# A change to a kernel

A Trainium2 kernel in Tile for eight cores. Each change is traced through the code before it is run; then its result is given, and at the end why.

## The kernel

This version passes the check below. Lines that stand in the diff are not repeated here, as marked.

~~~python
import ml_dtypes
import numpy as np
import concourse.bass as bass
from concourse import mybir
from concourse.kernels.custom_comms.mesh import tile_mesh_allgather_device
from contextlib import ExitStack
BF = mybir.dt.bfloat16
F32 = mybir.dt.float32
AF = mybir.ActivationFunctionType
OP = mybir.AluOpType
AX = mybir.AxisListType
D, H, DH = 256, 16, 16
S, SQ, CTX = 1024, 512, 77
NE, FF = 8, 1024
I32 = mybir.dt.int32
PSUM = bass.MemoryType.PSUM
CHUNKS = ((0, 256), (256, 256))
def input_shard_spec():
    return {
        "x": (("core_a", "core_b"), None, None),
        "ctx_1024": (("core_a", "core_b"), None, None),
    }
def _tables():
    il = np.arange(128)
    q = np.zeros((128, SQ))
    kown = np.zeros((128, SQ))
    koth = np.zeros((2, 128, SQ))
    for j in range(4):
        for qb in range(4):
            sl = slice(128 * qb, 128 * qb + 128)
            q[32 * j + 16 + qb, sl] = 1
            q[32 * j + 20 + qb, sl] = 1
            q[32 * j + 24 + qb, sl] = il
            for lb in range(4):
                kl = slice(128 * lb, 128 * lb + 128)
                for tab, dist in ((kown, lb - qb), (koth[0], lb + 4 - qb), (koth[1], lb - 4 - qb)):
                    s = np.sign(dist)
                    tab[32 * j + 16 + qb, kl] = -4 * 128 * abs(dist)
                    tab[32 * j + 20 + qb, kl] = -4 * s * il
                    tab[32 * j + 24 + qb, kl] = 4 * s
        kown[32 * j + 28 : 32 * j + 30] = 1
        koth[:, 32 * j + 28 : 32 * j + 30] = 1
    slope = np.zeros((128, 4))
    for t in range(4):
        for j in range(4):
            slope[32 * j + 16 : 32 * j + 28, t] = 0.5 ** (4 * t + j)
            slope[32 * j + 28 : 32 * j + 32, t] = 1
    dist = np.abs(il[:, None] - il[None, :]).astype(np.float32)
    selb = np.zeros((128, 128))
    for j in range(4):
        selb[32 * j + 16, 32 * j : 32 * j + 32] = 1
    return q, kown, koth, slope, dist, selb
def kernel(tc, ins, outs):
    nc = tc.nc
    ins = {k: v[:] for k, v in ins.items()}
    out = outs[0][:].rearrange("b s d -> (b s) d")
    bf = lambda a: np.ascontiguousarray(a).astype(ml_dtypes.bfloat16)
    tq, tko, tkx, tslope, tdist, tselb = _tables()
    c_id = nc.inline_tensor(bf(np.eye(128)), name="c_id")
    c_q = nc.inline_tensor(bf(tq), name="c_q")
# ... lines 61 to 67 stand in the diff
    def sync(a, b):
        tc.add_manual_dep(a.ins, b.ins.name, mybir.DependencyInfo(mybir.DependencyClass.Sync, mybir.DependencyReason.DATA), reason="order")
    with ExitStack() as es:
        cst = es.enter_context(tc.tile_pool(name="cst", bufs=1))
        wk = es.enter_context(tc.tile_pool(name="wk", bufs=2))
        pp = es.enter_context(tc.tile_pool(name="pp", bufs=8))
        ps2 = es.enter_context(tc.tile_pool(name="ps2", bufs=3, space=PSUM))
        ps1 = es.enter_context(tc.tile_pool(name="ps1", bufs=1, space=PSUM))
        def C(shape, dt, name):
            return cst.tile(shape, dt, name=name)
        def big(shape, dt, name):
# ... lines 79 to 111 stand in the diff
        vaug = C([128, 8, H, 32], BF, "vaug")
        nc.gpsimd.memset(wqT[:, :, :, 16:32], 0.0)
# ... lines 114 to 151 stand in the diff
                nc.tensor.transpose(p[:, 128 * i : 128 * i + 128], wqkv[:, i, 128 * c : 128 * c + 128], ident[:])
            pv = p[:].rearrange("p (h w e) -> p h w e", h=H, w=3)
# ... lines 154 to 232 stand in the diff
            for c in range(2):
                nc.gpsimd.tensor_copy(wop[:, c, :, :, 0:16], woutr[:, c, :].rearrange("p (t j e) -> p t j e", t=4, j=4))
            for t in range(4):
                p = pt([128, 256], BF, "wT2")
# ... lines 237 to 252 stand in the diff
            wvec = C([128, 2], F32, "wvec")
            for lw, rw, dst in ((xw["Wk"], xw["Wq"], mT), (xw["Wv"], xWoT, nT)):
                p = pt([128, 2, D], F32, "mp")
                for a in range(2):
# ... lines 257 to 262 stand in the diff
                    nc.tensor.matmul(p[:, a : a + 1], xw["Wk"][:, c, 128 * a : 128 * a + 128], bqc(c), start=c == 0, stop=c == 1)
            for a in range(2):
                for c in range(2):
# ... lines 266 to 290 stand in the diff
            if chain[0] is not None:
                nosync(insts[0], chain[0])
            chain[0] = insts[-1]
        def attention(q0, Q, hooks):
            nk = 512 // Q
            nb = 8 // nk
            batches = [(t, b) for t in range(4) for b in range(nb)]
            live = {}
            accs = {}
            def scores(n):
                t, b = batches[n]
                sps = [big([128, 2, nk, Q], F32, "sp") for _ in range(2)]
                mm = []
                for kk in range(nk):
                    kb = b * nk + kk
                    for j in range(4):
                        r = 32 * j
                        mm.append(nc.tensor.matmul(sps[j // 2][:, j % 2, kk, :], kT[r : r + 32, t, kb // 4, 128 * (kb % 4) : 128 * (kb % 4) + 128], qT[r : r + 32, t, q0 : q0 + Q], start=True, stop=True, skip_group_check=True))
                pe_block(mm)
                live[n] = sps
            def exps(n):
                t, b = batches[n]
                out = []
                for pr, sp in enumerate(live[n]):
                    pe = pp.tile([128, 2, nk, Q], BF, name="pe")
                    a = nc.scalar.activation(pe[:], sp[:], AF.Exp, scale=0.25)
                    for kk in range(nk):
                        kb = b * nk + kk
                        o = 128 * kb - q0
                        if 0 <= o < Q:
                            h0 = 4 * t + 2 * pr
                            nc.gpsimd.tensor_tensor(pe[:, :, kk, o : o + 128], pe[:, :, kk, o : o + 128], ex[:, h0 : h0 + 2, :], OP.mult)
                    out.append(pe)
                live[n] = out
                return a
            def pv(n):
                t, b = batches[n]
                if b == 0:
                    accs[t] = ps1.tile([128, Q], F32, name="acc", tag="acc")
                acc = accs[t]
                pes = live.pop(n)
                mm = []
                for kk in range(nk):
                    kb = b * nk + kk
                    for j in range(4):
                        mm.append(nc.tensor.matmul(acc[32 * j : 32 * j + 32, :], vaug[:, kb, 4 * t + j, :], pes[j // 2][:, j % 2, kk, :], start=kb == 0, stop=kb == 7, skip_group_check=True))
                pe_block(mm)
                if b == nb - 1:
                    finish(t)
            def finish(t):
                acc = accs.pop(t)
                oraw = wk.tile([128, Q], BF, name="oraw")
                nc.vector.tensor_copy(oraw[:], acc[:])
                lb = pt([128, Q], F32, "lb")
                nc.tensor.matmul(lb[:], selb[:], oraw[:], start=True, stop=True)
                rl = wk.tile([128, Q], F32, name="rl")
                nc.vector.tensor_scalar(rl[:], lb[:], 1e-30, 0.0, OP.subtract, OP.max)
                nc.vector.reciprocal(rl[:], rl[:])
                nc.vector.tensor_tensor(attT[:, t, q0 : q0 + Q], oraw[:], rl[:], OP.mult)
            scores(0)
            for n in range(len(batches)):
                if n + 1 < len(batches):
                    scores(n + 1)
                a = exps(n)
                if n >= 1:
                    pv(n - 1)
                for f in hooks.get(n, ()):
                    f(a)
            pv(len(batches) - 1)
# ... lines 360 to 379 stand in the diff
                nm = wk.tile([128, 1], F32, name="nm")
                nc.vector.tensor_reduce(nm[:], p[:], AX.X, OP.max)
                nc.vector.tensor_scalar(nm[:], nm[:], -1.0 / 16, None, OP.mult)
                px = wk.tile([128, CTX], BF, name="px")
                ls = wk.tile([128, 1], F32, name="ls")
# ... lines 385 to 404 stand in the diff
                nc.vector.tensor_tensor(lg[:], p[:], brb[:], OP.add)
                m8 = wk.tile([128, 8], F32, name="m8")
                nc.vector.max(m8[:], lg[:])
                nm = wk.tile([128, 1], F32, name="nm2")
                nc.vector.tensor_scalar(nm[:], m8[:, 0:1], -1.0, None, OP.mult)
                ee = wk.tile([128, NE], F32, name="ee")
                nc.scalar.activation(ee[:], lg[:], AF.Exp, bias=nm[:])
                s2 = wk.tile([128, 1], F32, name="s2")
                nc.vector.scalar_tensor_tensor(wm[:, tt, :], lg[:], m8[:, 1:2], ee[:], OP.is_ge, OP.mult, accum_out=s2[:])
# ... lines 414 to 446 stand in the diff
            every = C([128, 8, nt * D], BF, "every%d" % k)
            nc.vector.tensor_copy(mine[:], res[:, q0 // 128 : q0 // 128 + nt, :].rearrange("p t d -> p (t d)"))
            tile_mesh_allgather_device(tc, every[:], mine[:], "R p f -> S p R f", replica_groups=[list(range(8))])
            o = out.rearrange("(r t p) d -> p r t d", r=8, p=128)
            for r in range(8):
# ... lines 452 to 473 stand in the diff
~~~

## The check

Each version is built for the chip and then run in the instruction-level simulator with its race detector on. The run must end, and the outputs must be finite and agree with the reference within bounds. A version can fail by a data race, a semaphore race, a deadlock, NaN or inf, wrong values, a read of memory that it has not written, or a refusal by the build. The simulator fills memory that was never written with NaN and refuses most reads of bytes that still belong to an earlier tile. Tile gives a tile its slot at its first write; tiles of one tag take their slots in the order in which the code first writes them, while other ready work may be reordered; a deadlock over slots is found when the kernel is built. The race detector takes semaphore waits and drains, with what follows from them, as order. Queue order serves between TensorE's matmuls and transposes, except in the row-tile case below; on another engine it does not order a compute instruction's write after an earlier compute instruction's read, whatever the distance. It also counts as data races, when nothing orders them, two engines on one PSUM bank and 32-partition quadrant, reads included; two matmuls from different row tiles of one tiling mode into one bank and quadrant; and two Pool instructions in which different Q7 cores both read or both write the same 16 partitions, the cores being counted from each operand's start partition. A wait on an engine's compute instruction covers its earlier compute instructions. Most reads of SBUF or PSUM bytes last written under another tensor's name are refused, padding included.

## Change 1, to the kernel above

~~~diff
--- before.py
+++ after.py
@@ -61,7 +61,6 @@
     c_ko = nc.inline_tensor(bf(tko), name="c_ko")
     c_kx = nc.inline_tensor(bf(tkx), name="c_kx")
     c_sl = nc.inline_tensor(tslope.astype(np.float32), name="c_sl")
-    c_dist = nc.inline_tensor(tdist, name="c_dist")
     c_selb = nc.inline_tensor(bf(tselb), name="c_selb")
     def nosync(a, b):
         tc.add_manual_dep(a.ins, b.ins.name, mybir.DependencyInfo(mybir.DependencyClass.NoSync, mybir.DependencyReason.DATA), reason="order")
@@ -79,33 +78,40 @@
             return ps2.tile(shape, dt, name=name, tag="sp")
         def pt(shape, dt, name):
             return ps1.tile(shape, dt, name=name, tag="ps1")
+        def order(insts):
+            for a, b in zip(insts, insts[1:]):
+                nosync(b, a)
+        xt = C([128, 8, D], BF, "xt")
+        wqkv = C([128, 6, D], BF, "wqkv")
+        ident = C([128, 128], BF, "ident")
+        qtab = C([128, SQ], BF, "qtab")
+        ktab = C([128, 2, SQ], BF, "ktab")
+        slope = C([128, 4], F32, "slope")
+        x = ins["x"]
         half = nc.sync.snap(nc.sync.partition_id() % 2)
-        xt = C([128, 8, D], BF, "xt")
-        x = ins["x"]
-        nc.sync.dma_start(xt[:, 0:4, :], x[0, bass.ds(half * 512, 512), :].rearrange("(t p) d -> p t d", p=128))
-        wqkv = C([128, 6, D], BF, "wqkv")
-        nc.scalar.dma_start(wqkv[:], ins["L0_attn_qkv_w"].rearrange("(i p) d -> p i d", p=128))
-        nc.sync.dma_start(xt[:, 4:8, :], x[0, bass.ds((1 - half) * 512, 512), :].rearrange("(t p) d -> p t d", p=128))
-        ident = C([128, 128], BF, "ident")
-        nc.scalar.dma_start(ident[:], c_id[:])
+        order([
+            nc.sync.dma_start(xt[:, 0:4, :], x[0, bass.ds(half * 512, 512), :].rearrange("(t p) d -> p t d", p=128)),
+            nc.sync.dma_start(xt[:, 4:8, :], x[0, bass.ds((1 - half) * 512, 512), :].rearrange("(t p) d -> p t d", p=128)),
+            nc.sync.dma_start(ktab[:, 1, :], c_kx[bass.ds(half, 1)].rearrange("o p s -> p (o s)")),
+        ])
+        order([
+            nc.scalar.dma_start(ident[:], c_id[:]),
+            nc.scalar.dma_start(wqkv[:], ins["L0_attn_qkv_w"].rearrange("(i p) d -> p i d", p=128)),
+            nc.scalar.dma_start(qtab[:], c_q[:]),
+            nc.scalar.dma_start(ktab[:, 0, :], c_ko[:]),
+        ])
+        rq = C([128, 128], BF, "rq")
+        nc.vector.memset(rq[0:32, :], 0.0)
+        qb = ins["L0_attn_qkv_b"].rearrange("(t j w e) -> t j w e", t=4, j=4, w=3)
+        disti = C([128, 128], I32, "disti")
         dist = C([128, 128], F32, "dist")
-        nc.gpsimd.dma_start(dist[:], c_dist[:])
-        qtab = C([128, SQ], BF, "qtab")
-        nc.scalar.dma_start(qtab[:], c_q[:])
-        ktab = C([128, 2, SQ], BF, "ktab")
-        nc.scalar.dma_start(ktab[:, 0, :], c_ko[:])
-        nc.sync.dma_start(ktab[:, 1, :], c_kx[bass.ds(half, 1)].rearrange("o p s -> p (o s)"))
-        slope = C([128, 4], F32, "slope")
-        nc.gpsimd.dma_start(slope[:], c_sl[:])
-        rows = C([128, 128], BF, "rows")
-        nc.vector.memset(rows[:], 0.0)
-        qb = ins["L0_attn_qkv_b"].rearrange("(t j w e) -> t j w e", t=4, j=4, w=3)
-        nc.gpsimd.dma_start(rows[70:74, :].rearrange("t (j e) -> t j e", j=4)[:, :, 0:16], qb[:, :, 0, :])
-        nc.gpsimd.dma_start(rows[0:64, :], ins["L0_ffn_b1"].rearrange("e (c f) -> (e c) f", f=128))
-        for i, n in enumerate(("L0_xattn_bq", "L0_xattn_bk", "L0_xattn_bv")):
-            nc.gpsimd.dma_start(rows[64 + 2 * i : 66 + 2 * i, :], ins[n].rearrange("(c f) -> c f", f=128))
-        bvb = C([128, H, DH], BF, "bvb")
-        nc.sync.dma_start(bvb[:], ins["L0_attn_qkv_b"].rearrange("(h w e) -> h w e", h=H, w=3)[:, 2, :].partition_broadcast(128))
+        order([
+            nc.gpsimd.iota(disti[:], [[1, 128]], base=0, channel_multiplier=-1),
+            nc.gpsimd.dma_start(rq[0:4, :].rearrange("t (j e) -> t j e", j=4)[:, :, 0:16], qb[:, :, 0, :]),
+            nc.gpsimd.dma_start(slope[:], c_sl[:]),
+            nc.gpsimd.dma_start(rq[4:8, :].rearrange("t (j e) -> t j e", j=4)[:, :, 0:16], qb[:, :, 2, :]),
+        ])
+        nc.vector.scalar_tensor_tensor(dist[:], disti[:], -1.0, disti[:], OP.mult, OP.max)
         wqT = C([128, 2, H, 32], BF, "wqT")
         wkT = C([128, 2, H, 32], BF, "wkT")
         wvT = C([128, 2, H, DH], BF, "wvT")
@@ -114,38 +120,39 @@
         nc.gpsimd.memset(wkT[:, :, :, 16:32], 0.0)
         nc.gpsimd.memset(vaug[:, :, :, 16:32], 1.0)
         def rsqrt(mv, n, tag):
-            v = wk.tile([128, n], F32, name=tag + "v", tag="rs_v")
-            y = wk.tile([128, n], F32, name=tag + "y", tag="rs_y")
-            a = wk.tile([128, n], F32, name=tag + "a", tag="rs_a")
-            u = wk.tile([128, n], F32, name=tag + "u", tag="rs_u")
+            v = wk.tile([128, n], F32, name=tag + "v", tag="rs_v", bufs=4)
+            y = wk.tile([128, n], F32, name=tag + "y", tag="rs_y", bufs=4)
+            a = wk.tile([128, n], F32, name=tag + "a", tag="rs_a", bufs=4)
+            u = wk.tile([128, n], F32, name=tag + "u", tag="rs_u", bufs=4)
             nc.vector.tensor_scalar(v[:], mv[:, :, 1], 1e-5, None, OP.add)
-            nc.vector.tensor_scalar(y[:].bitcast(I32), v[:].bitcast(I32), 1, None, OP.logical_shift_right)
-            nc.vector.tensor_scalar(y[:].bitcast(I32), y[:].bitcast(I32), -1.0, 1597463007.0, OP.mult, OP.add)
+            nc.vector.tensor_scalar(y[:].bitcast(I32), v[:].bitcast(I32), -0.5, 1597463007.0, OP.mult, OP.add)
             nc.vector.tensor_scalar(a[:], v[:], -0.5, None, OP.mult)
             for _ in range(3):
                 nc.vector.tensor_tensor(u[:], y[:], y[:], OP.mult)
                 nc.vector.tensor_tensor(u[:], u[:], a[:], OP.mult)
                 nc.vector.scalar_tensor_tensor(y[:], u[:], 1.5, y[:], OP.add, OP.mult)
             return y
-        def layernorm(src, n, dstT, name, xn=None):
-            st = wk.tile([128, n, 6], F32, name=name + "_st", tag="ln_st")
-            mv = wk.tile([128, n, 2], F32, name=name + "_mv", tag="ln_mv")
+        def layernorm(src, n, dstT, name, neng=None, eveng=None, ps=None):
+            st = wk.tile([128, n, 6], F32, name=name + "_st", tag="ln_st", bufs=4)
+            mv = wk.tile([128, n, 2], F32, name=name + "_mv", tag="ln_mv", bufs=4)
             for i in range(n):
                 nc.vector.bn_stats(st[:, i, :], src(i))
+            for i in range(n):
                 nc.vector.bn_aggr(mv[:, i, :], st[:, i, :])
             rs = rsqrt(mv, n, name)
-            if xn is None:
-                xn = wk.tile([128, n, D], BF, name=name + "_xn", tag="ln_xn")
-            p = big([128, 2, n * 128], BF, name + "_T")
+            xn = wk.tile([128, n, D], BF, name=name + "_xn", tag="ln_xn", bufs=4)
+            p = (ps or big)([128, 2, n * 128], BF, name + "_T")
             for i in range(n):
-                nc.vector.tensor_scalar(xn[:, i, :], src(i), mv[:, i, 0:1], rs[:, i : i + 1], OP.subtract, OP.mult)
+                (neng or nc.vector).tensor_scalar(xn[:, i, :], src(i), mv[:, i, 0:1], rs[:, i : i + 1], OP.subtract, OP.mult)
                 for c in range(2):
                     nc.tensor.transpose(p[:, c, 128 * i : 128 * i + 128], xn[:, i, 128 * c : 128 * c + 128], ident[:])
-            nc.vector.tensor_copy(dstT, p[:])
+            (eveng or nc.vector.tensor_copy)(dstT, p[:])
             return xn
         ex = C([128, H, 128], BF, "ex")
-        for h in range(H):
-            nc.scalar.activation(ex[:, h, :], dist[:], AF.Exp, scale=-(0.5**h))
+        def ex_heads(t):
+            for h in range(4 * t, 4 * t + 4):
+                nc.scalar.activation(ex[:, h, :], dist[:], AF.Exp, scale=-(0.5**h))
+        ex_heads(0)
         for c in range(2):
             p = big([128, 6 * 128], BF, "wT")
             for i in range(6):
@@ -154,79 +161,95 @@
             nc.scalar.copy(wqT[:, c, :, 0:16], pv[:, :, 0, :])
             nc.scalar.copy(wkT[:, c, :, 0:16], pv[:, :, 1, :])
             nc.scalar.copy(wvT[:, c], pv[:, :, 2, :])
-        cols = C([128, 128], F32, "cols")
-        colsb = C([128, 128], BF, "colsb")
-        p = big([128, 128], BF, "rowsT")
-        nc.tensor.transpose(p[:], rows[:], ident[:])
-        nc.scalar.copy(cols[:], p[:])
-        nc.scalar.copy(colsb[:], p[:])
-        b1c = lambda e, f: cols[:, e * 8 + f : e * 8 + f + 1]
-        bqc = lambda c: colsb[:, 64 + c : 65 + c]
-        bkc = lambda c: colsb[:, 66 + c : 67 + c]
-        bvc = lambda c: colsb[:, 68 + c : 69 + c]
-        qbc = lambda t: cols[:, 70 + t : 71 + t]
+        qcol = C([128, 4], F32, "qcol")
+        vcolb = C([128, 4], BF, "vcolb")
+        p = pt([128, 32], BF, "rqT")
+        nc.tensor.transpose(p[:], rq[0:32, :], ident[0:32, 0:32])
+        nc.scalar.copy(qcol[:], p[:, 0:4])
+        nc.scalar.copy(vcolb[:], p[:, 4:8])
         qT = C([128, 4, SQ], BF, "qT")
         kT = C([128, 4, 2, 512], BF, "kT")
         xnT = C([128, 2, S], BF, "xnT")
-        def prep_q(t):
-            p = big([128, 512], F32, "qp")
-            for c in range(2):
-                nc.tensor.matmul(p[:], wqT[:, c, 4 * t : 4 * t + 4, :].rearrange("p h e -> p (h e)"), xnT[:, c, 0:512], start=c == 0, stop=c == 1)
-            nc.vector.scalar_tensor_tensor(qT[:, t, :], p[:], qbc(t), qtab[:], OP.add, OP.add)
-        def prep_k(t, hf):
-            p = big([128, 512], F32, "kp")
-            for c in range(2):
-                nc.tensor.matmul(p[:], wkT[:, c, 4 * t : 4 * t + 4, :].rearrange("p h e -> p (h e)"), xnT[:, c, 512 * hf : 512 * hf + 512], start=c == 0, stop=c == 1)
-            nc.vector.scalar_tensor_tensor(kT[:, t, hf, :], ktab[:, hf, :], slope[:, t : t + 1], p[:], OP.mult, OP.add)
-        def prep_v(kb):
-            p = big([128, 2, 256], F32, "vp")
+        def prep_q(t, lo=0, n=512, ps=None):
+            p = (ps or pt)([128, n], F32, "qp")
+            for c in range(2):
+                nc.tensor.matmul(p[:], wqT[:, c, 4 * t : 4 * t + 4, :].rearrange("p h e -> p (h e)"), xnT[:, c, lo : lo + n], start=c == 0, stop=c == 1)
+            nc.vector.scalar_tensor_tensor(qT[:, t, lo : lo + n], p[:], qcol[:, t : t + 1], qtab[:, lo : lo + n], OP.add, OP.add)
+        def prep_k(t, hf, lo=0, n=512, ps=None):
+            p = (ps or pt)([128, n], F32, "kp")
+            for c in range(2):
+                nc.tensor.matmul(p[:], wkT[:, c, 4 * t : 4 * t + 4, :].rearrange("p h e -> p (h e)"), xnT[:, c, 512 * hf + lo : 512 * hf + lo + n], start=c == 0, stop=c == 1)
+            nc.vector.scalar_tensor_tensor(kT[:, t, hf, lo : lo + n], ktab[:, hf, lo : lo + n], slope[:, t : t + 1], p[:], OP.mult, OP.add)
+        def prep_v(kb, ps=None):
+            p = (ps or pt)([128, 2, 256], F32, "vp")
             for i in range(2):
                 for c in range(2):
                     nc.tensor.matmul(p[:, i, :], xnT[:, c, 128 * (kb + i) : 128 * (kb + i) + 128], wvT[:, c].rearrange("p h e -> p (h e)"), start=c == 0, stop=c == 1)
-            for i in range(2):
-                nc.vector.tensor_tensor(vaug[:, kb + i, :, 0:16], p[:, i, :].rearrange("p (h e) -> p h e", h=H), bvb[:], OP.add)
-        layernorm(lambda i: xt[:, i, :], 4, xnT[:, :, 0:512], "ln1a")
-        prep_q(0)
-        prep_k(0, 0)
-        layernorm(lambda i: xt[:, 4 + i, :], 4, xnT[:, :, 512:1024], "ln1b")
-        prep_k(0, 1)
+            nc.vector.tensor_copy(vaug[:, kb : kb + 2, :, 0:16], p[:].rearrange("p i (h e) -> p i h e", h=H))
+        layernorm(lambda i: xt[:, i, :], 2, xnT[:, :, 0:256], "ln1a")
+        prep_q(0, 0, 256, big)
+        prep_k(0, 0, 0, 256, big)
+        layernorm(lambda i: xt[:, 2 + i, :], 2, xnT[:, :, 256:512], "ln1b")
+        prep_k(0, 0, 256, 256)
         prep_v(0)
-        def bcast(src, name, n=128, eng=nc.gpsimd):
-            t = C([n, src.shape[-1]], BF, name)
-            eng.dma_start(t[:], src.partition_broadcast(n))
-            return t
+        layernorm(lambda i: xt[:, 4 + i, :], 2, xnT[:, :, 512:768], "ln1c", neng=nc.gpsimd, ps=pt)
+        layernorm(lambda i: xt[:, 6 + i, :], 2, xnT[:, :, 768:1024], "ln1d", neng=nc.gpsimd, ps=pt)
+        rows = C([128, 128], BF, "rows")
+        nc.vector.memset(rows[:], 0.0)
         selb = C([128, 128], BF, "selb")
-        nc.gpsimd.dma_start(selb[:], c_selb[:])
-        outbb = bcast(ins["L0_attn_out_b"], "outbb")
-        brb = bcast(ins["L0_ffn_b_router"], "brb")
-        bo1 = bcast(ins["L0_xattn_bo"], "bo1", n=1)
+        outb1 = C([1, D], BF, "outb1")
+        brb = C([128, NE], BF, "brb")
+        bo1 = C([1, D], BF, "bo1")
         woutr = C([128, 2, D], BF, "woutr")
-        nc.gpsimd.dma_start(woutr[:], ins["L0_attn_out_w"].rearrange("(c p) d -> p c d", p=128))
-        xw = {}
-        for n in ("Wq", "Wk", "Wv", "Wo"):
-            xw[n] = C([128, 2, D], BF, "x" + n)
-            nc.gpsimd.dma_start(xw[n][:], ins["L0_xattn_" + n].rearrange("(c p) d -> p c d", p=128))
+        xw = {n: C([128, 2, D], BF, "x" + n) for n in ("Wq", "Wk", "Wv", "Wo")}
         ctxr = C([CTX, D], BF, "ctxr")
-        nc.gpsimd.dma_start(ctxr[:], ins["ctx_1024"][0])
         wrt = C([128, 2, NE], BF, "wrt")
-        nc.gpsimd.dma_start(wrt[:], ins["L0_ffn_W_router"].rearrange("(c p) e -> p c e", p=128))
         b2t = C([NE, D], BF, "b2t")
-        nc.gpsimd.dma_start(b2t[:], ins["L0_ffn_b2"])
         ones1 = C([1, 128], BF, "ones1")
         nc.gpsimd.memset(ones1[:], 1.0)
         w1 = C([128, NE, 2, FF], BF, "w1")
         w2 = C([128, NE, 8, D], BF, "w2")
-        def load_experts(after):
+        def late_loads(after):
+            ld = [
+                (selb[:], c_selb[:]),
+                (woutr[:], ins["L0_attn_out_w"].rearrange("(c p) d -> p c d", p=128)),
+                (xw["Wo"][:], ins["L0_xattn_Wo"].rearrange("(c p) d -> p c d", p=128)),
+                (ctxr[:], ins["ctx_1024"][0]),
+                (xw["Wk"][:], ins["L0_xattn_Wk"].rearrange("(c p) d -> p c d", p=128)),
+                (xw["Wq"][:], ins["L0_xattn_Wq"].rearrange("(c p) d -> p c d", p=128)),
+                (xw["Wv"][:], ins["L0_xattn_Wv"].rearrange("(c p) d -> p c d", p=128)),
+                (rows[0:64, :], ins["L0_ffn_b1"].rearrange("e (c f) -> (e c) f", f=128)),
+            ]
+            ld += [(rows[64 + 2 * i : 66 + 2 * i, :], ins["L0_xattn_" + n].rearrange("(c f) -> c f", f=128)) for i, n in enumerate(("bq", "bk", "bv"))]
+            ld += [
+                (outb1[:], ins["L0_attn_out_b"].partition_broadcast(1)),
+                (bo1[:], ins["L0_xattn_bo"].partition_broadcast(1)),
+                (brb[:], ins["L0_ffn_b_router"].partition_broadcast(128)),
+                (wrt[:], ins["L0_ffn_W_router"].rearrange("(c p) e -> p c e", p=128)),
+                (b2t[:], ins["L0_ffn_b2"]),
+            ]
             for e in range(NE):
-                a = nc.sync.dma_start(w1[:, e], ins["L0_ffn_W1"][e].rearrange("(c p) f -> p c f", p=128))
-                nc.sync.dma_start(w2[:, e], ins["L0_ffn_W2"][e].rearrange("(c p) d -> p c d", p=128))
-                if e == 0:
-                    sync(a, after)
+                ld.append((w1[:, e], ins["L0_ffn_W1"][e].rearrange("(c p) f -> p c f", p=128)))
+                ld.append((w2[:, e], ins["L0_ffn_W2"][e].rearrange("(c p) d -> p c d", p=128)))
+            prev = None
+            for d, s in ld:
+                a = nc.sync.dma_start(d, s)
+                sync(a, after)
+                if prev is not None:
+                    nosync(a, prev)
+                prev = a
         woT = C([128, 4, 2, 128], BF, "woT")
         xWoT = C([128, 2, D], BF, "xWoT")
         gT = C([128, 2, CTX], BF, "gT")
         kbr = C([1, CTX], BF, "kbr")
         vo = C([CTX, D], BF, "vo")
+        outr = C([1, D], BF, "outr")
+        cols = C([128, 72], F32, "cols")
+        colsb = C([128, 72], BF, "colsb")
+        b1c = lambda e, f: cols[:, e * 8 + f : e * 8 + f + 1]
+        bqc = lambda c: colsb[:, 64 + c : 65 + c]
+        bkc = lambda c: colsb[:, 66 + c : 67 + c]
+        bvc = lambda c: colsb[:, 68 + c : 69 + c]
         def late_weights():
             wop = C([128, 2, 4, 4, 32], BF, "wop")
             nc.gpsimd.memset(wop[:], 0.0)
@@ -237,16 +260,29 @@
                 for i in range(2):
                     nc.tensor.transpose(p[:, 128 * i : 128 * i + 128], wop[:, i, t].rearrange("p j e -> p (j e)"), ident[:])
                 nc.vector.tensor_copy(woT[:, t].rearrange("p c o -> p (c o)"), p[:])
+                yield
+            p = pt([1, D], F32, "obp")
+            for t in range(4):
+                nc.tensor.matmul(p[:], vcolb[:, t : t + 1], woT[:, t].rearrange("p c o -> p (c o)"), start=t == 0, stop=t == 3)
+            nc.vector.tensor_tensor(outr[:], p[:], outb1[:], OP.add)
+            yield
+            p = pt([128, 128], BF, "rowsT")
+            nc.tensor.transpose(p[:], rows[:], ident[:])
+            nc.vector.tensor_copy(cols[:], p[:, 0:72])
+            nc.vector.tensor_copy(colsb[:], p[:, 0:72])
+            yield
             p = pt([128, 2, 256], BF, "wT2")
             for c in range(2):
                 for i in range(2):
                     nc.tensor.transpose(p[:, c, 128 * i : 128 * i + 128], xw["Wo"][:, i, 128 * c : 128 * c + 128], ident[:])
             nc.vector.tensor_copy(xWoT[:], p[:])
+            yield
             ctxT = C([128, 2, CTX], BF, "ctxT")
             p = pt([128, 2, CTX + 1], BF, "ctxp")
             for c in range(2):
                 nc.tensor.transpose(p[:, c, 0:CTX], ctxr[:, 128 * c : 128 * c + 128], ident[0:CTX, 0:CTX])
             nc.vector.tensor_copy(ctxT[:], p[:, :, 0:CTX])
+            yield
             mT = C([128, 2, D], BF, "mT")
             nT = C([128, 2, D], BF, "nT")
             uvec = C([128, 2], BF, "uvec")
@@ -257,6 +293,7 @@
                     for c in range(2):
                         nc.tensor.matmul(p[:, a, :], lw[:, c, 128 * a : 128 * a + 128], rw[:, c, :], start=c == 0, stop=c == 1)
                 nc.vector.tensor_copy(dst[:], p[:])
+                yield
             p = pt([128, 4], F32, "up")
             for a in range(2):
                 for c in range(2):
@@ -266,25 +303,31 @@
                     nc.tensor.matmul(p[:, 2 + a : 3 + a], xw["Wq"][:, c, 128 * a : 128 * a + 128], bkc(c), start=c == 0, stop=c == 1)
             nc.vector.tensor_copy(uvec[:], p[:, 0:2])
             nc.vector.tensor_copy(wvec[:], p[:, 2:4])
+            yield
+            p = pt([128, 2, CTX], F32, "gp")
             for a in range(2):
-                p = pt([128, CTX], F32, "gp")
-                for c in range(2):
-                    nc.tensor.matmul(p[:], mT[:, c, 128 * a : 128 * a + 128], ctxT[:, c, :], start=c == 0, stop=c == 1)
-                nc.vector.tensor_scalar(gT[:, a, :], p[:], wvec[:, a : a + 1], None, OP.add)
+                for c in range(2):
+                    nc.tensor.matmul(p[:, a, :], mT[:, c, 128 * a : 128 * a + 128], ctxT[:, c, :], start=c == 0, stop=c == 1)
+            for a in range(2):
+                nc.vector.tensor_scalar(gT[:, a, :], p[:, a, :], wvec[:, a : a + 1], None, OP.add)
+            yield
             p = pt([1, CTX], F32, "kbp")
             for c in range(2):
                 nc.tensor.matmul(p[:], uvec[:, c : c + 1], ctxT[:, c, :], start=c == 0, stop=c == 1)
             nc.vector.tensor_copy(kbr[:], p[:])
+            yield
             c2 = C([1, D], BF, "c2")
             p = pt([1, D], F32, "c2p")
             for c in range(2):
                 nc.tensor.matmul(p[:], bvc(c), xWoT[:, c, :], start=c == 0, stop=c == 1)
             nc.vector.tensor_tensor(c2[:], p[:], bo1[:], OP.add)
+            yield
             p = pt([CTX, D], F32, "vop")
             for c in range(2):
                 nc.tensor.matmul(p[:], ctxT[:, c, :], nT[:, c, :], start=c == 0, stop=False)
             nc.tensor.matmul(p[:], ones1[:, 0:CTX], c2[:], start=False, stop=True)
             nc.vector.tensor_copy(vo[:], p[:])
+            yield
         attT = C([128, 4, SQ], BF, "attT")
         chain = [None]
         def pe_block(insts):
@@ -360,20 +403,22 @@
         res = C([128, 4, D], F32, "res")
         wm = C([128, 4, NE], F32, "wm")
         xn3T = C([128, 2, SQ], BF, "xn3T")
-        def middle(q0, Q):
+        def middle(q0, Q, ps):
             tts = range(q0 // 128, (q0 + Q) // 128)
             nt = len(tts)
             for tt in tts:
-                p = pt([128, 256], F32, "op")
+                p = ps([128, 256], F32, "op")
                 for t in range(4):
-                    nc.tensor.matmul(p[:], attT[:, t, 128 * tt : 128 * tt + 128], woT[:, t].rearrange("p c o -> p (c o)"), start=t == 0, stop=t == 3)
+                    nc.tensor.matmul(p[:], attT[:, t, 128 * tt : 128 * tt + 128], woT[:, t].rearrange("p c o -> p (c o)"), start=t == 0, stop=False)
+                nc.tensor.matmul(p[:], ones1[:], outr[:], start=False, stop=True)
                 nc.vector.tensor_tensor(res[:, tt, :], p[:], xt[:, tt, :], OP.add)
-                nc.vector.tensor_tensor(res[:, tt, :], res[:, tt, :], outbb[:], OP.add)
+                yield
             xn2T = wk.tile([128, 2, Q], BF, name="xn2T")
-            layernorm(lambda i: res[:, tts[i], :], nt, xn2T[:], "ln2")
+            layernorm(lambda i: res[:, tts[i], :], nt, xn2T[:], "ln2", ps=ps)
+            yield
             for i, tt in enumerate(tts):
                 tsl = slice(128 * i, 128 * i + 128)
-                p = pt([128, CTX], F32, "xs")
+                p = ps([128, CTX], F32, "xs")
                 for c in range(2):
                     nc.tensor.matmul(p[:], xn2T[:, c, tsl], gT[:, c, :], start=c == 0, stop=False)
                 nc.tensor.matmul(p[:], ones1[:, 0:128], kbr[:], start=False, stop=True)
@@ -385,20 +430,22 @@
                 nc.scalar.activation(px[:], p[:], AF.Exp, bias=nm[:], scale=1.0 / 16, accum_out=ls[:])
                 nc.vector.reciprocal(ls[:], ls[:])
                 nc.vector.tensor_scalar(px[:], px[:], ls[:], None, OP.mult)
-                p = pt([CTX, 128], BF, "pxT")
+                p = ps([CTX, 128], BF, "pxT")
                 nc.tensor.transpose(p[:], px[:], ident[:])
                 pxT = wk.tile([CTX, 128], BF, name="pxTs")
                 nc.vector.tensor_copy(pxT[:], p[:])
-                p = pt([128, D], F32, "xo")
+                p = ps([128, D], F32, "xo")
                 for c in range(2):
                     nc.tensor.matmul(p[:], xn2T[:, c, tsl], xWoT[:, c, :], start=c == 0, stop=False)
                 nc.tensor.matmul(p[:], pxT[:], vo[:], start=False, stop=True)
                 nc.vector.tensor_tensor(res[:, tt, :], p[:], res[:, tt, :], OP.add)
-            layernorm(lambda i: res[:, tts[i], :], nt, xn3T[:, :, q0 : q0 + Q], "ln3")
+                yield
+            layernorm(lambda i: res[:, tts[i], :], nt, xn3T[:, :, q0 : q0 + Q], "ln3", ps=ps)
+            yield
             wmb = wk.tile([128, nt, NE], BF, name="wmb")
             wmT = wk.tile([NE, nt, 128], BF, name="wmT")
             for i, tt in enumerate(tts):
-                p = pt([128, NE], F32, "lg")
+                p = ps([128, NE], F32, "lg")
                 for c in range(2):
                     nc.tensor.matmul(p[:], xn3T[:, c, 128 * tt : 128 * tt + 128], wrt[:, c, :], start=c == 0, stop=c == 1)
                 lg = wk.tile([128, NE], F32, name="lgs")
@@ -414,33 +461,36 @@
                 nc.vector.reciprocal(s2[:], s2[:])
                 nc.vector.tensor_scalar(wm[:, tt, :], wm[:, tt, :], s2[:], None, OP.mult)
                 nc.vector.tensor_copy(wmb[:, i, :], wm[:, tt, :])
-                p = pt([NE, 128], BF, "wmp")
+                p = ps([NE, 128], BF, "wmp")
                 nc.tensor.transpose(p[:], wmb[:, i, :], ident[:])
                 nc.vector.tensor_copy(wmT[:, i, :], p[:])
-                p = pt([128, D], F32, "b2p")
+                p = ps([128, D], F32, "b2p")
                 nc.tensor.matmul(p[:], wmT[:, i, :], b2t[:], start=True, stop=True)
                 nc.vector.tensor_tensor(res[:, tt, :], p[:], res[:, tt, :], OP.add)
-        def experts(q0, Q):
+                yield
+        def experts(q0, Q, ps):
             tts = range(q0 // 128, (q0 + Q) // 128)
             g = 512 // Q
             for e in range(NE):
                 hT = wk.tile([128, 8, Q], BF, name="hT")
-                for f0 in range(0, 8, 2 * g):
-                    p = big([128, 2, g, Q], F32, "hp")
-                    for i in range(2 * g):
+                for f0 in range(0, 8, 2):
+                    p = ps([128, 2, Q], F32, "hp")
+                    for i in range(2):
                         for c in range(2):
-                            nc.tensor.matmul(p[:, i // g, i % g, :], w1[:, e, c, 128 * (f0 + i) : 128 * (f0 + i) + 128], xn3T[:, c, q0 : q0 + Q], start=c == 0, stop=c == 1)
-                    for i in range(2 * g):
+                            nc.tensor.matmul(p[:, i, :], w1[:, e, c, 128 * (f0 + i) : 128 * (f0 + i) + 128], xn3T[:, c, q0 : q0 + Q], start=c == 0, stop=c == 1)
+                    for i in range(2):
                         f = f0 + i
-                        if i // g:
-                            nc.scalar.activation(hT[:, f, :], p[:, i // g, i % g, :], AF.Relu, bias=b1c(e, f))
+                        if i and ps is not pt:
+                            nc.scalar.activation(hT[:, f, :], p[:, i, :], AF.Relu, bias=b1c(e, f))
                         else:
-                            nc.vector.tensor_scalar(hT[:, f, :], p[:, i // g, i % g, :], b1c(e, f), 0.0, OP.add, OP.max)
+                            nc.vector.tensor_scalar(hT[:, f, :], p[:, i, :], b1c(e, f), 0.0, OP.add, OP.max)
+                    yield
                 for i, tt in enumerate(tts):
-                    p = pt([128, D], F32, "yp")
+                    p = ps([128, D], F32, "yp")
                     for f in range(8):
                         nc.tensor.matmul(p[:], hT[:, f, 128 * i : 128 * i + 128], w2[:, e, f, :], start=f == 0, stop=f == 7)
                     nc.vector.scalar_tensor_tensor(res[:, tt, :], p[:], wm[:, tt, e : e + 1], res[:, tt, :], OP.mult, OP.add)
+                    yield
         def gather(q0, Q, k):
             nt = Q // 128
             mine = C([128, nt * D], BF, "mine%d" % k)
@@ -452,22 +502,36 @@
                 eng = (nc.sync, nc.scalar)[r % 2]
                 eng.dma_start(o[:, r, q0 // 128 : q0 // 128 + nt, :], every[:, r, :].rearrange("p (t d) -> p t d", t=nt))
         hooks = {
-            0: [lambda a: load_experts(a), lambda a: prep_v(2)],
-            1: [lambda a: prep_q(1), lambda a: prep_v(4)],
-            2: [lambda a: prep_k(1, 0), lambda a: prep_v(6)],
-            3: [lambda a: prep_k(1, 1), lambda a: prep_q(2)],
-            5: [lambda a: prep_k(2, 0)],
-            6: [lambda a: prep_k(2, 1)],
-            7: [lambda a: prep_q(3)],
+            0: [lambda a: late_loads(a), lambda a: prep_v(2), lambda a: prep_k(0, 1)],
+            1: [lambda a: prep_v(4), lambda a: prep_v(6), lambda a: prep_q(0, 256, 256)],
+            2: [lambda a: prep_q(1), lambda a: prep_k(1, 0), lambda a: ex_heads(1)],
+            3: [lambda a: prep_k(1, 1)],
+            5: [lambda a: prep_q(2), lambda a: prep_k(2, 0)],
+            6: [lambda a: prep_k(2, 1), lambda a: ex_heads(2)],
+            8: [lambda a: prep_q(3)],
             9: [lambda a: prep_k(3, 0)],
-            10: [lambda a: prep_k(3, 1)],
-            12: [lambda a: late_weights()],
+            10: [lambda a: prep_k(3, 1), lambda a: ex_heads(3)],
         }
-        for k, (q0, Q) in enumerate(CHUNKS):
-            attention(q0, Q, hooks if k == 0 else {})
-            if k > 0:
-                experts(*CHUNKS[k - 1])
-                gather(*CHUNKS[k - 1], k - 1)
-            middle(q0, Q)
-        experts(*CHUNKS[-1])
-        gather(*CHUNKS[-1], len(CHUNKS) - 1)
+        def pull(g, n):
+            for _ in range(n):
+                if next(g, "end") == "end":
+                    return False
+            return True
+        lw = late_weights()
+        for n in range(10, 16):
+            hooks.setdefault(n, []).append(lambda a: pull(lw, 3))
+        def chain_a():
+            yield from middle(*CHUNKS[0], pt)
+            yield from experts(*CHUNKS[0], pt)
+        ga = chain_a()
+        attention(*CHUNKS[0], hooks)
+        pull(lw, 99)
+        attention(*CHUNKS[1], {n: [lambda a: pull(ga, 2)] for n in range(1, 16)})
+        gb = middle(*CHUNKS[1], big)
+        more = True
+        while pull(gb, 1):
+            more = pull(ga, 3)
+        pull(ga, 999)
+        gather(*CHUNKS[0], 0)
+        pull(experts(*CHUNKS[1], big), 999)
+        gather(*CHUNKS[1], 1)
~~~

### Trace

1. The diff, in order.
 - `c_dist` goes; `disti` comes from an iota, and `dist` from one DVE instruction.
 - Prologue DMAs are ordered by NoSync edges; `rq` holds Q and V biases; `bvb` and `outbb` go.
 - `rsqrt`, `layernorm`: `bufs=4` tags, fused seed, optional Pool normalise, optional PSUM pool.
 - `ex` is built in four groups by `ex_heads`.
 - `qcol`/`vcolb` come from a 32-row transpose; `prep_q/k` take ranges, and `prep_q/k/v` default to `pt`.
 - `late_loads` moves weights to the sync queue; `cols` shrinks to 72.
 - `late_weights`, `middle`, `experts` become generators; `outr` is new; `gp` is one tile.
 - `experts` uses `[128, 2, Q]`; hooks and the driver interleave the phases.

2. Distance table. The iota gives f - p. `scalar_tensor_tensor(dist, disti, -1.0, disti, mult, max)` gives max(-(f-p), f-p) = |f-p|, at most 127 and exact in fp32. Both inputs start at partition 0. This equals the removed table.

3. Bias rows. `memset(rq[0:32, :], 0.0)` precedes two DMAs, rows 0:4 with w=0 and rows 4:8 with w=2. The transpose reads all 32 rows, so every byte is written. Column t, partition 32j+e holds head 4t+j. `qcol` takes 0:4 and `vcolb` 4:8. Does leaving the V bias out of `vaug` change the answer? Softmax weights sum to 1, so the bias adds a constant row through Wo: `outr = sum_t vcolb[:, t]^T woT[:, t] + outb1`. `woT` is permuted the same way, and rows 16:32 of both are zero. `middle` adds `ones1 x outr` inside the accumulation group, with stop moved to that matmul. The algebra holds.

4. The seed: `v` as int32 times -0.5 plus 1597463007. For v = 1: 1065353216/2 = 532676608, giving 1064786399, near the old value. The Trainium skill says the DVE computes in fp32, so tens of integer units are lost, harmless before three Newton steps.

5. PSUM sizes. `sp` is 2*2*256*4 = 4096 B, 2 banks, times 3 = 6. `ps1` and `acc` take one each: 8. New `pt` users: `prep_q` 512*4 = 2048; `prep_v` 2048; layernorm n=2: 2*256*2 = 1024; `hp` 2*256*4 = 2048; `gp` 2*77*4 = 616. None exceeds a bank.

6. Are keys and queries ready? Q=256 gives nk=2, nb=4, 16 batches. scores(0) reads kT half 0 columns 0:256; scores(1) 256:512; both precede attention. scores(2), in trip 1, needs half 1: `prep_k(0, 1)` is hook 0. scores(4), trip 3: q1 and k(1,0) in hook 2. scores(6), trip 5: k(1,1) in hook 3. scores(8), trip 7: hook 5. scores(10), trip 9: hook 6. scores(12), trip 11: hooks 8 and 9. scores(14), trip 13: hook 10. Chunk 1 reads qT 256:512; t=0 by hook 1, the rest by full-width calls.

7. Values: pv(0) needs kb 0,1 by `prep_v(0)`; pv(1) in trip 2 has hook 0; pv(2) and pv(3) in trips 3 and 4 have hook 1. `ex` heads 4..7 are read in trip 4 (hook 2), 8..11 in trip 8 (hook 6), 12..15 in trip 12 (hook 10). All written earlier.

8. Late loads start after `a` of trip 0; `late_weights` first runs in hook 10. Each destination is a named tile with a recorded dependency. `rows` is memset, then rows 0:70 loaded, and the transpose reads all 128. Columns read go up to 69, below 72. `late_weights` has 4+1+1+1+1+2+1+1+1+1+1 = 15 yields; six hooks pull 18, and `pull(lw, 99)` stands behind them. `woT`, `gT`, `vo`, `outr` exist before `ga` starts. Do loads moved from Pool to sync cast? The Trainium skill ties casts to SWDGE. Input dtypes are not printed; x, qkv and expert weights already went by hardware queues into BF tiles, so one bf16 dtype is indicated.

9. Does an interleaved generator hold the single `ps1` slot across a yield? In `late_weights` every `p` is copied before the yield. In `middle`, `op`, `xs`, `pxT`, `xo`, `lg`, `wmp`, `b2p` are each consumed before the next request. In `experts`, `hp` is read by the relus and `yp` by the update before yielding. `lb` of `finish` therefore waits only on work that needs nothing later. No cycle.

10. Other slots across yields: `xn2T`, `wmb`, `wmT` in `wk`, 2 slots, one tile per chunk; `hT[e]` waits for the reads of `hT[e-2]`. `ga` has 8 yields in middle and 48 in experts, 56. Attention 1 pulls 30, so middle 0 is finished before `gb` starts. The gb loop pulls 24 (54), and the 999 pull ends it before `gather(0)`. Scores keep their own `sp` order; `gb` takes `sp` only after attention 1 in code.

11. `experts` with `big`: `p[:, 0, :]` is bytes 0..1023 and `p[:, 1, :]` 1024..2047, one bank. DVE reads the first and ScalarE the second, where the old shape used separate banks. Is that a bank conflict? The Trainium skill's PSUM page makes even read against read a collision. Both accesses are to one tile, however, and Tile's bank tracker serialises any two engines on one bank within a tensor. Closed, at some cost in time. `start=True` for i=1 clears bits of the same bank, but group i=0 has stopped and nothing adds to it later. `gp` is alike.

12. Pool: `tensor_scalar` for ln1c and ln1d reads xt and pointer scalars in SBUF and writes SBUF, start partition 0 throughout. PSUM is untouched by Pool. `wop` memset and copies also start at 0.

13. Row tiles: `rqT` uses K=32 alone in its slot, and the next `ps1` user waits for the ScalarE copies. The K=1 `outr` matmul follows K=128 ones at the same origin, another tiling mode. Scores still put neighbouring j in different banks.

14. Weighing: no certain fault appears. The riskiest new access is the DVE and ScalarE pair on one bank of `hp`, closed by same-tile bank serialisation. Residual risk is the unprinted dtypes and builder acceptance of the iota and mixed int operands. The forecast is a pass.

Verdict before the run: it passes the check (chance of passing: 80 in 100).

### Result

The version passed the check.

## Why change 1 passed

A near version read memory that it had not written, or went out of bounds:

~~~text
concourse.bass_interp.WorkerFailure: Worker process crashed during simulation: 1 (exit code 1), 2 (exit code 1), 3 (exit code 1), 4 (exit code 1), 5 (exit code 1), 6 (exit code 1), 7 (exit code 1), 8 (exit code 1)
Worker 1 raised RuntimeError: Attempt to read data for sbuf tensor kT_172 (id: 23) accessed memory that's uninitialized
(The other workers' errors are in this exception's `raised`, and on stderr.)
~~~

From that version to this one:

~~~diff
--- before.py
+++ after.py
@@ -505,6 +505,6 @@
             0: [lambda a: late_loads(a), lambda a: prep_v(2), lambda a: prep_k(0, 1)],
             1: [lambda a: prep_v(4), lambda a: prep_v(6), lambda a: prep_q(0, 256, 256)],
-            2: [lambda a: prep_q(1), lambda a: ex_heads(1)],
-            3: [lambda a: prep_k(1, 0), lambda a: prep_k(1, 1)],
+            2: [lambda a: prep_q(1), lambda a: prep_k(1, 0), lambda a: ex_heads(1)],
+            3: [lambda a: prep_k(1, 1)],
             5: [lambda a: prep_q(2), lambda a: prep_k(2, 0)],
             6: [lambda a: prep_k(2, 1), lambda a: ex_heads(2)],
~~~

The easiest break is reading a `kT` slice before the code has written it. In `attention`, trip n calls `scores(n + 1)` before its hooks, so a hook's output is first usable by the scores of the next trip. With Q=256, nk is 2 and nb is 4, so batch 4 is (t=1, b=0). `scores(4)` is issued in trip 3 and reads `kT` at t=1, `kb // 4` = 0, columns 0:256.

Here hook 2 holds `prep_k(1, 0)`, which writes that slice one trip earlier. `prep_k(1, 1)` may stay in hook 3, because half 1 is first read by `scores(6)` in trip 5.

The near version kept `prep_k(1, 0)` in hook 3, which runs after `scores(4)`. Tile records dependencies in code order, so it had no earlier write for that read to wait for, and the run stopped with "sbuf tensor kT_172 (id: 23) accessed memory that's uninitialized". The message names the tensor but not the slice. It is t=1, half 0: the two versions differ only in where `prep_k(1, 0)` is called, and with that call in hook 2 the run passes. The deciding rule is in the code's call order, and the refusal of unwritten bytes comes from the check.

The trace in hindsight. The forecast was right. Step 6 decided it: "scores(4), trip 3: q1 and k(1,0) in hook 2" names the write that the near version makes too late, k(1,0); its q1 stays in hook 2. Step 13 says "Scores still put neighbouring j in different banks", and `sps[j // 2][:, j % 2, kk, :]` with nk=2 and Q=256 bears it out: j=0 and j=1 are in different banks of one tile, and j=1 and j=2 are in different tiles. Its "another tiling mode" for the K=1 matmul was stated without a line or page that gives the mode. The kernel before the change already put such a matmul, with `kbr`, behind K=128 ones in one group and passed. Step 8 inferred the input dtypes from other loads that already used the hardware queues, and step 14 left the iota and the int operands to builder acceptance. The pass settles these for the build and simulator only.

To carry over. When producer calls are moved between the hooks of a software-pipelined loop, work out for each slice the trip in which its first reader is issued, counting the look-ahead, and check that the writer is called earlier in code order.
